# A change to a kernel

A Trainium2 kernel in Tile for eight cores. Each change is traced through the code before it is run; then its result is given, and at the end why.

## The inputs

From the reference program:

~~~python
kernel_name = 'mk_prb_d1_jaxref_r8_0222c1'
~~~

The reference program's inputs, by name, type and shape, before any split over the cores:

~~~text
L0_attn_q_input: bfloat16 [4, 512, 256]
L0_attn_Wq: bfloat16 [256, 256]
L0_attn_bq: bfloat16 [256]
L0_attn_Wk: bfloat16 [16, 256]
L0_attn_bk: bfloat16 [16]
L0_attn_Wv: bfloat16 [16, 256]
L0_attn_bv: bfloat16 [16]
L0_attn_Wo: bfloat16 [256, 256]
L0_attn_bo: bfloat16 [256]
L0_ffn_w_router: bfloat16 [256, 32]
L0_ffn_corr_bias: bfloat16 [32]
L0_ffn_gate_w: bfloat16 [32, 256, 176]
L0_ffn_up_w: bfloat16 [32, 256, 176]
L0_ffn_down_w: bfloat16 [32, 176, 256]
L0_ffn_sh_gate_w: bfloat16 [256, 352]
L0_ffn_sh_up_w: bfloat16 [256, 352]
L0_ffn_sh_down_w: bfloat16 [352, 256]
~~~

## The kernel

This version passes the check below.

~~~python
import concourse.bass as bass
import concourse.tile as tile
from concourse import mybir
from concourse.masks import make_identity
BF = mybir.dt.bfloat16
F32 = mybir.dt.float32
ALU = mybir.AluOpType
ACT = mybir.ActivationFunctionType
AX = mybir.AxisListType
T = 512
NT = 4
D = 256
E = 32
EL = 16
M = 176
NH = 8
JG = 11
JR = 2 * JG
JT = JR + 2
SAFE2 = 4900.0
ALL8 = [list(range(8))]
PE, DVE, ACTE, POOL, SP = (mybir.EngineType.PE, mybir.EngineType.DVE, mybir.EngineType.Activation, mybir.EngineType.Pool, mybir.EngineType.SP)
def input_shard_spec():
    b = ("core_a", "core_b")
    return {
        "L0_attn_q_input": (b, None, None),
        "L0_attn_Wq": ("hbm", None),
        "L0_attn_bq": ("hbm",),
        "L0_attn_Wo": (None, "hbm"),
        "L0_ffn_gate_w": ("hbm", None, None),
        "L0_ffn_up_w": ("hbm", None, None),
        "L0_ffn_down_w": ("hbm", None, None),
        "L0_ffn_sh_gate_w": (None, "hbm"),
        "L0_ffn_sh_up_w": (None, "hbm"),
        "L0_ffn_sh_down_w": ("hbm", None),
    }
def kernel(tc, ins, outs):
    nc = tc.nc
    out = outs[0]
    x_d = ins["L0_attn_q_input"]
    with (
        tc.sbuf_pool(name="const", bufs=1) as cp,
        tc.sbuf_pool(name="wts", bufs=1) as wp,
        tc.sbuf_pool(name="act", bufs=1) as ap,
        tc.sbuf_pool(name="small", bufs=1) as sp,
        tc.sbuf_pool(name="work", bufs=4) as kp,
        tc.manual_schedule(),
    ):
        x_sb = ap.tile([128, NT, D], BF, name="x_sb")
        xr = x_d[0, :, :].rearrange("(n p) d -> p n d", p=128)
        wq_sb = wp.tile([128, D], BF, name="wq_sb")
        wkv_sb = wp.tile([32, D], BF, name="wkv_sb")
        wr = wp.tile([128, 2, E], BF, name="wr")
        gw = wp.tile([128, 2, EL + 1, M], BF, name="gw")
        uw = wp.tile([128, 2, EL + 1, M], BF, name="uw")
        dw = wp.tile([128, JT, D], BF, name="dw")
        cbias = wp.tile([128, E], BF, name="cbias")
        wo_sb = wp.tile([128, 2, 128], BF, name="wo_sb")
        bo_b = wp.tile([128, D], BF, name="bo_b")
        nc.sync.dma_start(out=x_sb[:, 0:2, :], in_=xr[:, 0:2, :])
        nc.scalar.dma_start(out=x_sb[:, 2:4, :], in_=xr[:, 2:4, :])
        nc.sync.dma_start(out=wq_sb[:], in_=ins["L0_attn_Wq"][:, :])
        nc.scalar.dma_start(out=wkv_sb[0:16, :], in_=ins["L0_attn_Wk"][:, :])
        nc.gpsimd.dma_start(out=wkv_sb[16:32, :], in_=ins["L0_attn_Wv"][:, :])
        nc.scalar.preload_act_table_set("natural_log_exp_and_others")
        nc.sync.dma_start(out=gw[:, :, EL, :], in_=ins["L0_ffn_sh_gate_w"][:, :].rearrange("(p k) m -> p k m", k=2))
        nc.sync.dma_start(out=uw[:, :, EL, :], in_=ins["L0_ffn_sh_up_w"][:, :].rearrange("(p k) m -> p k m", k=2))
        for g in range(2):
            for w, nm in ((gw, "L0_ffn_gate_w"), (uw, "L0_ffn_up_w")):
                for k in range(2):
                    nc.sync.dma_start(out=w[:, k, g * 8 : (g + 1) * 8, :],
                                      in_=ins[nm][g * 8 : (g + 1) * 8, :, :].rearrange("e (p k) m -> k p e m", k=2)[k])
        for g in range(2):
            nc.sync.dma_start(out=dw[:, g * JG : (g + 1) * JG, :],
                              in_=ins["L0_ffn_down_w"][g * 8 : (g + 1) * 8, :, :].rearrange("e m h -> (e m) h").rearrange("(p j) h -> p j h", j=JG))
        nc.sync.dma_start(out=dw[:, JR, :], in_=ins["L0_ffn_sh_down_w"][0:128, :])
        nc.sync.dma_start(out=dw[0:48, JR + 1, :], in_=ins["L0_ffn_sh_down_w"][128:176, :])
        wqT = wp.tile([128, 2, 2, 4, 32], BF, name="wqT")
        wkT = wp.tile([128, 2, 4, 32], BF, name="wkT")
        wvT = wp.tile([128, 2, 17], BF, name="wvT")
        bq_r = wp.tile([1, 2, 4, 32], BF, name="bq_r")
        bk_r = wp.tile([1, 4, 32], BF, name="bk_r")
        bv_r = wp.tile([1, 17], BF, name="bv_r")
        ones = cp.tile([128, 128], BF, name="ones")
        eps = sp.tile([128, 1], F32, name="eps")
        nc.vector.memset(ones[:], 1.0)
        nc.vector.memset(wqT[:], 0.0)
        nc.vector.memset(bq_r[:], 0.0)
        nc.vector.memset(bk_r[:], 0.0)
        nc.vector.memset(bv_r[:], 1.0)
        nc.vector.memset(bk_r[:, :, 16:17], 1.0)
        nc.vector.memset(eps[:], 1e-5)
        nc.vector.memset(wkT[:], 0.0)
        nc.vector.memset(wvT[:], 0.0)
        kz = ap.tile([128, 4, T], BF, name="kz")
        nc.vector.memset(kz[:], 0.0)
        ident = cp.tile([128, 128], BF, name="ident")
        make_identity(nc, ident[:])
        nc.gpsimd.dma_start(out=bq_r[:, :, :, 0:16], in_=ins["L0_attn_bq"][:].rearrange("(o s j d) -> o (s j) d", o=1, s=2, j=4))
        nc.gpsimd.dma_start(out=bk_r[:, :, 0:16], in_=ins["L0_attn_bk"][:].unsqueeze(0).unsqueeze(0).broadcast_to([1, 4, 16]))
        nc.gpsimd.dma_start(out=bv_r[:, 0:16], in_=ins["L0_attn_bv"][:].unsqueeze(0))
        nc.gpsimd.dma_start(out=wr[:], in_=ins["L0_ffn_w_router"][:, :].rearrange("(p k) e -> p k e", k=2))
        nc.gpsimd.dma_start(out=cbias[:], in_=ins["L0_ffn_corr_bias"][:].partition_broadcast(128))
        hsel = sp.tile([128, 4], BF, name="hsel")
        with nc.allow_low_precision("0 / 1 sums"):
            nc.vector.tensor_reduce(out=hsel[:], in_=ident[:].rearrange("p (j d) -> p j d", d=32), axis=AX.X, op=ALU.add)
        nmask = cp.tile([128, 128], F32, name="nmask")
        nc.gpsimd.memset(nmask[:], 0.0)
        nc.gpsimd.affine_select(out=nmask[:], in_=nmask[:], pattern=[[-1, 128]], base=0, channel_multiplier=1,
                                compare_op=ALU.is_gt, fill=-1e30)
        mpad = ap.tile([128, NT, 4, 32], BF, name="mpad")
        nc.gpsimd.memset(mpad[:], 0.0)
        nc.gpsimd.dma_start(out=wo_sb[:], in_=ins["L0_attn_Wo"][:, :].rearrange("(n p) h -> p n h", p=128))
        nc.gpsimd.dma_start(out=bo_b[:], in_=ins["L0_attn_bo"][:].partition_broadcast(128))
        shw = wp.tile([128, 2, 112], BF, name="shw")
        nc.gpsimd.memset(shw[:, :, 48:64], 0.0)
        nc.gpsimd.tensor_copy(out=shw[:, :, 0:48], in_=gw[:, :, EL, 128:176])
        nc.gpsimd.tensor_copy(out=shw[:, :, 64:112], in_=uw[:, :, EL, 128:176])
        pid = nc.gpsimd.partition_id()
        e_lo = (pid % 2) * EL
        stats = sp.tile([128, NT, 6], F32, name="stats")
        mv = sp.tile([128, NT, 2], F32, name="mv")
        rstd = sp.tile([128, NT], F32, name="rstd")
        xn = ap.tile([128, NT, D], BF, name="xn")
        xnT = ap.tile([128, 2, T], BF, name="xnT")
        xT = ap.tile([128, 2, T], BF, name="xT")
        qT = ap.tile([128, 2, T], BF, name="qT")
        sq = ap.tile([128, 3, T], BF, name="sq")
        v1 = ap.tile([128, NT, 17], BF, name="v1")
        woT = wp.tile([128, D], BF, name="woT")
        bcol = sp.tile([128, 3], F32, name="bcol")
        lgs = sp.tile([128, NT + 1, E], F32, name="lgs")
        flag = sp.tile([128, 1], mybir.dt.int32, name="flag")
        at = ap.tile([128, NT, 128], BF, name="at")
        hT = ap.tile([128, JT, T], BF, name="hT")
        cB = ap.tile([128, 2, T], BF, name="cB")
        mrow = sp.tile([128, NT, 4], F32, name="mrow")
        with tc.psum_pool(name="ps_p", bufs=1) as pp:
            xn_ps = [pp.tile([128, 2, 2, 128], BF, name=f"xn_ps{m}") for m in range(2)]
            w_ps = pp.tile([128, 2, 256], BF, name="w_ps")
            xt_ps = [pp.tile([128, 2, 2, 128], BF, name="xt_ps0", tag="w0")]
            warm = pp.tile([128, T], F32, name="warm")
            xt_ps.append(pp.tile([128, 2, 2, 128], BF, name="xt_ps1", tag="w1"))
            m_ps = pp.tile([128, T], F32, name="m_ps")
            k_ps = pp.tile([128, T], F32, name="k_ps")
            lg = m_ps[:, 0 : (NT + 1) * E].rearrange("p (n e) -> p n e", e=E)
            v_ps = m_ps[:, 192 : 192 + NT * 17].rearrange("p (n d) -> p n d", d=17)
            b_ps = m_ps[:, 300:303]
            wz = wqT[:, 0:2].rearrange("p k s j d -> p (k s j d)")
            def warmup(n):
                for i in range(n):
                    nc.tensor.matmul(warm[:], lhsT=ones[:], rhs=ones[:].unsqueeze(1).broadcast_to([128, 4, 128]), start=True, stop=True)
            def xt(m):
                for n in (2 * m, 2 * m + 1):
                    for k in range(2):
                        nc.tensor.transpose(xt_ps[m][:, n % 2, k, :], x_sb[:, n, k::2], ident[:])
            def xtcopy(m):
                nc.scalar.copy(out=xT[:, :, m * 256 : (m + 1) * 256].rearrange("p k (n t) -> p n k t", n=2), in_=xt_ps[m][:])
            def rs(m):
                r2 = rstd[:, 2 * m : 2 * m + 2]
                nc.scalar.activation(out=r2, in_=mv[:, 2 * m : 2 * m + 2, 1], func=ACT.Ln, bias=eps[:])
                nc.scalar.activation(out=r2, in_=r2, func=ACT.Exp, scale=-0.5)
            def xnorm(m):
                for n in (2 * m, 2 * m + 1):
                    nc.vector.tensor_scalar(out=xn[:, n, :], in0=x_sb[:, n, :], scalar1=mv[:, n, 0:1], scalar2=rstd[:, n : n + 1],
                                            op0=ALU.subtract, op1=ALU.mult)
            def xnt(m):
                for n in (2 * m, 2 * m + 1):
                    for k in range(2):
                        nc.tensor.transpose(xn_ps[m][:, n % 2, k, :], xn[:, n, k::2], ident[:])
                (nc.vector.tensor_copy if m else nc.scalar.copy)(
                    out=xnT[:, :, m * 256 : (m + 1) * 256].rearrange("p k (n t) -> p n k t", n=2), in_=xn_ps[m][:])
            warmup(5)
            for m in range(2):
                for n in (2 * m, 2 * m + 1):
                    nc.vector.bn_stats(out=stats[:, n, :], in_=x_sb[:, n, :])
                for n in (2 * m, 2 * m + 1):
                    nc.vector.bn_aggr(out=mv[:, n, :], in_=stats[:, n, :])
            xt(0)
            rs(0)
            xtcopy(0)
            warmup(1)
            for k in range(2):
                nc.tensor.transpose(w_ps[:, k, 0:128], wq_sb[:, k::2], ident[:])
                nc.tensor.transpose(w_ps[:, k, 128:160], wkv_sb[:, k::2], ident[0:32, 0:32])
            xt(1)
            rs(1)
            xtcopy(1)
            xnorm(0)
            xnorm(1)
            nc.vector.tensor_copy(out=wkT[:, :, :, 0:16], in_=w_ps[:, :, 128:144].unsqueeze(2).broadcast_to([128, 2, 4, 16]))
            nc.vector.tensor_copy(out=wqT[:, :, :, :, 0:16].rearrange("p k s j d -> p k (s j) d"),
                                  in_=w_ps[:, :, 0:128].rearrange("p k (a d) -> p k a d", d=16))
            warmup(1)
            xnt(0)
            nc.scalar.preload_act_table_set("exp_and_others")
            for s in range(2):
                nc.tensor.matmul(b_ps[:, s : s + 1], lhsT=bq_r[:, s, :, :].rearrange("o j d -> o (j d)"), rhs=ones[0:1, 0:1], start=True, stop=True)
            nc.tensor.matmul(b_ps[:, 2:3], lhsT=bk_r[:].rearrange("o j d -> o (j d)"), rhs=ones[0:1, 0:1], start=True, stop=True)
            xnt(1)
            nc.vector.tensor_copy(out=bcol[:], in_=b_ps)
            nc.vector.tensor_copy(out=wvT[:, :, 0:16], in_=w_ps[:, :, 144:160])
            q_ps = [pp.tile([128, T], F32, name=f"q_ps{s}", tag=f"w{s}") for s in range(2)]
            for k in range(2):
                nc.tensor.matmul(k_ps[:], lhsT=wkT[:, k, :, :].rearrange("p j d -> p (j d)"), rhs=xnT[:, k, :], start=(k == 0), stop=(k == 1))
            for s in range(2):
                for k in range(2):
                    nc.tensor.matmul(q_ps[s][:], lhsT=wqT[:, k, s, :, :].rearrange("p j d -> p (j d)"), rhs=xnT[:, k, :], start=(k == 0), stop=(k == 1))
            def kcopy(j, lo, hi):
                p = slice(32 * j, 32 * j + 32)
                if j < 2:
                    nc.scalar.activation(out=kz[p, j, lo:hi], in_=k_ps[p, lo:hi], func=ACT.Identity, bias=bcol[p, 2:3])
                else:
                    nc.vector.tensor_scalar(out=kz[p, j, lo:hi], in0=k_ps[p, lo:hi], scalar1=bcol[p, 2:3], scalar2=None, op0=ALU.add)
            def qcopy(s):
                nc.vector.tensor_scalar(out=qT[:, s, :], in0=q_ps[s][:], scalar1=bcol[:, s : s + 1], scalar2=0.25, op0=ALU.add, op1=ALU.mult)
            def square(i, t):
                nc.vector.tensor_tensor(out=sq[:, i, :], in0=t, in1=t, op=ALU.mult)
            kcopy(0, 0, 128)
            kcopy(1, 0, 128)
            qcopy(0)
            kcopy(0, 128, T)
            kcopy(1, 128, T)
            qcopy(1)
            for n in range(NT):
                for k in range(2):
                    nc.tensor.matmul(v_ps[:, n, :], lhsT=xnT[:, k, n * 128 : (n + 1) * 128], rhs=wvT[:, k, :], start=(k == 0), stop=False)
                nc.tensor.matmul(v_ps[:, n, :], lhsT=ones[0:1, :], rhs=bv_r[:], start=False, stop=True)
            for k in range(2):
                nc.tensor.matmul(lg[:, NT, :], lhsT=ones[:], rhs=wr[:, k, :], start=(k == 0), stop=(k == 1))
            for n in range(NT):
                for k in range(2):
                    nc.tensor.matmul(lg[:, n, :], lhsT=xT[:, k, n * 128 : (n + 1) * 128], rhs=wr[:, k, :], start=(k == 0), stop=(k == 1))
            nc.vector.tensor_copy(out=v1[:], in_=v_ps)
            nc.vector.tensor_copy(out=lgs[:], in_=lg)
            square(0, qT[:, 0, :])
            square(1, qT[:, 1, :])
            square(2, kz[:, 0, :])
            kcopy(2, 0, T)
            kcopy(3, 0, T)
        with (
            tc.psum_pool(name="ps_st", bufs=2, reuse_waits="tile") as pst,
            tc.psum_pool(name="ps_f", bufs=3, reuse_waits="tile") as pf,
            tc.psum_pool(name="ps_o", bufs=1, reuse_waits="tile") as po,
        ):
            KB = ((0,), (1, 3), (2,))
            UW = (512, 512, 256)
            qTf = qT[:].rearrange("p s t -> p (s t)")
            def scores(u, s):
                pair, i = divmod(u, 3)
                st = pst.tile([128, 2, T], F32, name="st", tag="st")
                for hh in range(2):
                    j = (2 * pair + hh) % 4
                    c = 0
                    for sb in KB[i]:
                        w = T - 128 * sb
                        nc.tensor.matmul(st[:, hh, c : c + w], lhsT=kz[:, j, sb * 128 : (sb + 1) * 128], rhs=qTf[:, bass.ds(s * T + sb * 128, w)],
                                         start=True, stop=True, skip_group_check=True)
                        c += w
                return st
            pu = {}
            def newp(u):
                i = u % 3
                pu[u] = kp.tile([128, 2, UW[i]], BF, name=f"p{i}", tag=f"p{i}", bufs=3)
            def expo(u, st):
                nc.scalar.activation(out=pu[u][:], in_=st[:, :, 0 : UW[u % 3]], func=ACT.Exp)
            def mask(u):
                c = 0
                for sb in KB[u % 3]:
                    d = pu[u][:, :, c : c + 128]
                    nc.gpsimd.affine_select(out=d, in_=d, pattern=[[0, 2], [1, 128]], base=0, channel_multiplier=-1,
                                            compare_op=ALU.is_gt, fill=0.0)
                    c += T - 128 * sb
            def pv(h, o):
                pair, hh = divmod(h, 2)
                for n in range(NT):
                    for sb in range(n + 1):
                        p = pu[3 * pair + (0, 1, 2, 1)[sb]]
                        c = (384 if sb == 3 else 0) + (n - sb) * 128
                        nc.tensor.matmul(o[:, h % 4, n, :], lhsT=p[:, hh, c : c + 128], rhs=v1[:, sb, :], start=(sb == 0), stop=(sb == n))
            def norm(s, o):
                den = kp.tile([128, 4, NT, 1], F32, name="den")
                nc.vector.tensor_scalar(out=den[:], in0=o[:, :, :, 16:17], scalar1=1e-37, scalar2=None, op0=ALU.max)
                nc.vector.reciprocal(out=den[:], in_=den[:])
                nc.vector.tensor_tensor(out=at[:, :, bass.ds(s * 64, 64)].rearrange("p n (h d) -> p h n d", d=16), in0=o[:, :, :, 0:16],
                                        in1=den[:].broadcast_to([128, 4, NT, 16]), op=ALU.mult)
            def row_max(s):
                for n in range(NT):
                    w = (n + 1) * 128
                    nh = min(4, T // w)
                    for j in range(0, 4, nh):
                        t = pf.tile([128, T], F32, name="s_ps", tag="f")
                        tv = t[:, 0 : nh * w].rearrange("p (j s) -> p j s", j=nh)
                        nc.tensor.matmul(tv, lhsT=qTf[:, bass.ds(s * T + n * 128, 128)], rhs=kz[:, j : j + nh, 0:w], start=True, stop=True)
                        nc.vector.tensor_tensor(out=tv[:, :, w - 128 : w], in0=tv[:, :, w - 128 : w],
                                                in1=nmask[:].unsqueeze(1).broadcast_to([128, nh, 128]), op=ALU.add)
                        nc.vector.tensor_reduce(out=mrow[:, n, j : j + nh], in_=tv, axis=AX.X, op=ALU.max, negate=True)
                    if n == 0:
                        nc.vector.memset(mrow[0:1, 0, :], 0.0)
                    nc.vector.tensor_copy(out=mpad[:, n, :, 16:17], in_=mrow[:, n, :].unsqueeze(2))
                t = pf.tile([128, T], BF, name="m_ps", tag="f")
                for n in range(NT):
                    nc.tensor.transpose(t[:, n * 128 : (n + 1) * 128], mpad[:, n, :, :].rearrange("p j d -> p (j d)"), ident[:])
                qs = qTf[:, bass.ds(s * T, T)]
                nc.vector.tensor_tensor(out=qs, in0=qs, in1=t[:], op=ALU.add)
            def bound():
                qn = po.tile([128, NT, 3, 4], F32, name="qn_ps", tag="o")
                for n in range(NT):
                    for s in (0, 1):
                        nc.tensor.matmul(qn[:, n, s, :], lhsT=sq[:, s, n * 128 : (n + 1) * 128], rhs=hsel[:], start=True, stop=True)
                    nc.tensor.matmul(qn[:, n, 2, 0:1], lhsT=sq[:, 2, n * 128 : (n + 1) * 128], rhs=ones[:, 0:1], start=True, stop=True)
                b2 = sp.tile([128, 2], BF, name="b2")
                nc.vector.tensor_reduce(out=b2[:, 0:1], in_=qn[:, :, 0:2, :], axis=AX.XYZ, op=ALU.max)
                nc.vector.tensor_reduce(out=b2[:, 1:2], in_=qn[:, :, 2, 0:1], axis=AX.XY, op=ALU.max)
                yield
                br = po.tile([128, 2, 128], F32, name="br_ps", tag="o")
                for a in range(2):
                    nc.tensor.matmul(br[0:1, a, :], lhsT=b2[:, a : a + 1], rhs=ident[:], start=True, stop=True)
                b1 = sp.tile([128, 3], F32, name="b1")
                nc.vector.tensor_reduce(out=b1[0:1, 0:2], in_=br[0:1, :, :], axis=AX.X, op=ALU.max)
                nc.vector.tensor_tensor(out=b1[0:1, 2:3], in0=b1[0:1, 0:1], in1=b1[0:1, 1:2], op=ALU.mult)
                nc.vector.tensor_scalar(out=flag[0:1, :], in0=b1[0:1, 2:3], scalar1=SAFE2, scalar2=None, op0=ALU.is_le)
                yield
            r1 = sp.tile([128, NT, E], F32, name="r1")
            msk = sp.tile([128, NT, E], F32, name="msk")
            sc = sp.tile([128, NT, E], F32, name="sc")
            sfc = sp.tile([128, NT, E], F32, name="sfc")
            cmb = sp.tile([128, NT, EL], BF, name="cmb")
            def router():
                nc.gpsimd.tensor_tensor(out=r1[:], in0=lgs[:, NT, :].unsqueeze(1).broadcast_to([128, NT, E]),
                                                in1=mv[:, :, 0:1].broadcast_to([128, NT, E]), op=ALU.mult)
                nc.gpsimd.tensor_tensor(out=r1[:], in0=lgs[:, 0:NT, :], in1=r1[:], op=ALU.subtract)
                nc.gpsimd.tensor_tensor(out=r1[:], in0=r1[:], in1=rstd[:].unsqueeze(2).broadcast_to([128, NT, E]), op=ALU.mult)
                yield
                nc.scalar.activation(out=sc[:], in_=r1[:], func=ACT.Exp, scale=-1.0)
                yield
                nc.gpsimd.tensor_scalar(out=sc[:], in0=sc[:], scalar1=1.0, scalar2=None, op0=ALU.add)
                nc.vector.reciprocal(out=sc[:], in_=sc[:])
                nc.gpsimd.tensor_tensor(out=sfc[:], in0=sc[:], in1=cbias[:].unsqueeze(1).broadcast_to([128, NT, E]), op=ALU.add)
                yield
                v4 = sfc[:].rearrange("p n (g a b) -> p (n g) a b", a=2, b=2)
                mx = sp.tile([128, NT * 8, 2], F32, name="mx")
                mn = sp.tile([128, NT * 8, 2], F32, name="mn")
                gs = sp.tile([128, NT * 8], F32, name="gs")
                nc.vector.tensor_tensor(out=mx[:], in0=v4[:, :, :, 0], in1=v4[:, :, :, 1], op=ALU.max)
                nc.vector.tensor_tensor(out=mn[:], in0=v4[:, :, :, 0], in1=v4[:, :, :, 1], op=ALU.min)
                nc.vector.tensor_tensor(out=mn[:], in0=mx[:], in1=mn[:], op=ALU.add)
                nc.vector.tensor_tensor(out=gs[:], in0=mx[:, :, 0], in1=mx[:, :, 1], op=ALU.add)
                nc.vector.tensor_tensor(out=mn[:, :, 0], in0=mn[:, :, 0], in1=mn[:, :, 1], op=ALU.max)
                nc.vector.tensor_tensor(out=gs[:], in0=gs[:], in1=mn[:, :, 0], op=ALU.max)
                yield
                t8 = sp.tile([128, NT, 8], F32, name="t8")
                for n in range(NT):
                    nc.vector.max(out=t8[:, n, :], in_=gs[:, n * 8 : (n + 1) * 8])
                pen = sp.tile([128, NT, 8], F32, name="pen")
                gs3 = gs[:].rearrange("p (n g) -> p n g", g=8)
                nc.vector.tensor_tensor(out=pen[:], in0=gs3, in1=t8[:, :, 3:4].broadcast_to([128, NT, 8]), op=ALU.is_lt)
                yield
                nc.vector.scalar_tensor_tensor(
                    out=msk[:].rearrange("p n (g a) -> p (n g) a", a=4),
                    in0=pen[:].rearrange("p n g -> p (n g)").unsqueeze(2).broadcast_to([128, NT * 8, 4]), scalar=-1e30,
                    in1=sfc[:].rearrange("p n (g a) -> p (n g) a", a=4), op0=ALU.mult, op1=ALU.add)
                t8b = sp.tile([128, NT, 8], F32, name="t8b")
                for n in range(NT):
                    nc.vector.max(out=t8b[:, n, :], in_=msk[:, n, :])
                nc.vector.tensor_tensor(out=msk[:], in0=msk[:], in1=t8b[:, :, 5:6].broadcast_to([128, NT, E]), op=ALU.is_ge)
                yield
            def cols(w, jt, k):
                if jt < JR:
                    g, j = divmod(jt, JG)
                    return w[:, k, g * 8 : (g + 1) * 8, :].rearrange("p e m -> p (e m)")[:, j::JG]
                return w[:, k, EL, 0:128]
            def gate_up(jt, pool, tag):
                g = pool.tile([128, T], F32, name="g_ps", tag=tag)
                if jt == JT - 1:
                    for k in range(2):
                        nc.tensor.matmul(g[0:112, :], lhsT=shw[:, k, :], rhs=xnT[:, k, :], start=(k == 0), stop=(k == 1))
                    yield g, None
                    yield g[0:48, :], g[64:112, :]
                    return
                for k in range(2):
                    nc.tensor.matmul(g[:], lhsT=cols(gw, jt, k), rhs=xnT[:, k, :], start=(k == 0), stop=(k == 1))
                yield g, None
                u = pool.tile([128, T], F32, name="u_ps", tag=tag)
                for k in range(2):
                    nc.tensor.matmul(u[:], lhsT=cols(uw, jt, k), rhs=xnT[:, k, :], start=(k == 0), stop=(k == 1))
                yield g[:], u[:]
            def early_tanh(jt, g):
                r = 128 if jt < JT - 1 else 48
                e = kp.tile([128, T], F32, name="eg", tag="eg", bufs=2)
                nc.scalar.activation(out=e[0:r, :], in_=g, func=ACT.Tanh, scale=0.5)
                return e[0:r, :]
            def early_mul(jt, e, g, u):
                r = 128 if jt < JT - 1 else 48
                nc.vector.scalar_tensor_tensor(out=e, in0=e, scalar=1.0, in1=g, op0=ALU.add, op1=ALU.mult)
                nc.vector.scalar_tensor_tensor(out=hT[0:r, jt, :], in0=e, scalar=0.5, in1=u, op0=ALU.mult, op1=ALU.mult)
            def attend(units, set_of, fill=None):
                o = None
                for u in range(units + 3):
                    if u < units:
                        st = scores(u, set_of(u))
                        newp(u)
                        expo(u, st)
                        mask(u)
                    if fill:
                        fill(u)
                    if u >= 5 and (u - 5) % 3 == 0:
                        pair = (u - 5) // 3
                        if pair % 2 == 0:
                            o = po.tile([128, 4, NT, 17], F32, name="o_ps", tag="o")
                        for h in (2 * pair, 2 * pair + 1):
                            pv(h, o)
                        if pair % 2:
                            norm(set_of(3 * pair), o)
            gens, rt, bd = {}, router(), bound()
            def gate(jt):
                gens[jt] = gate_up(jt, pf, "f")
                next(gens[jt])
            def up(jt):
                g, u = next(gens[jt])
                early_mul(jt, early_tanh(jt, g), g, u)
            STEPS = {
                0: (lambda: next(rt),),
                1: (lambda: gate(JR),),
                2: (lambda: up(JR), lambda: next(rt)),
                3: (lambda: next(bd), lambda: gate(JR + 1), lambda: up(JR + 1), lambda: next(rt)),
                4: (lambda: next(bd), lambda: gate(0), lambda: next(rt)),
                5: (lambda: up(0),),
                6: (lambda: gate(1), lambda: next(rt)),
                7: (lambda: up(1), lambda: next(rt)),
                9: (lambda: gate(2),),
                10: (lambda: up(2),),
                11: (lambda: gate(3), lambda: up(3)),
                12: (lambda: gate(4), lambda: up(4)),
            }
            def fill(u):
                for step in STEPS.get(u, ()):
                    step()
            attend(12, lambda u: u // 6, fill)
            safe = nc.values_load(flag[0:1, 0:1], engines=(PE, DVE, ACTE, POOL, SP), min_val=0, max_val=1)
            with tc.If(safe < 1, preferred_fallthrough_block=False):
                with tc.For_i(0, 2) as s:
                    row_max(s)
                    attend(6, lambda u: s)
        xb = ap.tile([128, NT, D], F32, name="xb")
        cx = sp.tile([128, NT, EL, 16], BF, name="cx")
        nc.gpsimd.tensor_tensor(out=cmb[:], in0=msk[:, :, bass.ds(e_lo, EL)], in1=sc[:, :, bass.ds(e_lo, EL)], op=ALU.mult)
        nc.gpsimd.tensor_copy(out=cx[:], in_=cmb[:].unsqueeze(3).broadcast_to([128, NT, EL, 16]))
        for n in range(NT):
            nc.gpsimd.tensor_tensor(out=xb[:, n, :], in0=x_sb[:, n, :], in1=bo_b[:], op=ALU.add)
        atT = ap.tile([128, NT, 128], BF, name="atT")
        po_sb = ap.tile([128, NT, D], BF, name="po_sb")
        every = ap.tile([128, NT, 8, D], BF, name="every")
        fin = ap.tile([128, NT, 4, D], BF, name="fin")
        out_r = out[:, :, :].rearrange("b (n p) d -> n p b d", p=128)
        with tc.psum_pool(name="ps_gu", bufs=7, reuse_waits="tile") as pg, tc.psum_pool(name="ps_x", bufs=1, reuse_waits="tile") as px:
            def rows(jt):
                gen = gate_up(jt, pg, "gu")
                next(gen)
                g, u = next(gen)
                sg = kp.tile([128, T], BF, name="sg")
                nc.scalar.activation(out=sg[:], in_=g, func=ACT.Silu)
                nc.vector.tensor_tensor(out=hT[:, jt, :], in0=u, in1=sg[:], op=ALU.mult)
            def weigh(j0, j1):
                n = j1 - j0
                nc.vector.tensor_tensor(out=hT[:, j0:j1, :], in0=hT[:, j0:j1, :],
                                        in1=cB[:, j0 // JG, :].unsqueeze(1).broadcast_to([128, n, T]), op=ALU.mult)
            WEIGH = {8: (0, 2), 9: (2, 4), 10: (4, 6), 11: (6, 8), 12: (8, 10), 13: (10, 11), 15: (11, 13), 16: (13, 15),
                     18: (15, 17), 20: (17, 19), 21: (19, 22)}
            for jt in range(5, JR):
                rows(jt)
                if jt == 5:
                    t = px.tile([128, D], BF, name="tpo", tag="x")
                    for k in range(2):
                        nc.tensor.transpose(t[:, k * 128 : (k + 1) * 128], wo_sb[:, k, :], ident[:])
                    nc.scalar.copy(out=woT[:], in_=t[:])
                if jt in (6, 7):
                    t = px.tile([128, T], BF, name="cb_ps", tag="x")
                    for n in range(NT):
                        nc.tensor.transpose(t[:, n * 128 : (n + 1) * 128],
                                            cx[:, n, (jt - 6) * 8 : (jt - 5) * 8, :].rearrange("p e r -> p (e r)"), ident[:])
                    nc.scalar.copy(out=cB[:, jt - 6, :], in_=t[:])
                if jt == 8:
                    t = px.tile([128, T], BF, name="at_ps", tag="x")
                    for n in range(NT):
                        nc.tensor.transpose(t[:, n * 128 : (n + 1) * 128], at[:, n, :], ident[:])
                    nc.scalar.copy(out=atT[:].rearrange("p n t -> p (n t)"), in_=t[:])
                if jt in WEIGH:
                    weigh(*WEIGH[jt])
            with tc.collective(replica_groups=ALL8, shared_outs=[every[:]], sems=4) as cc:
                def finish(n):
                    cc.wait_inc(cc.sems[n], 16, acquire=[every[:, n, :, :]])
                    ev = every[:, n, :, :].rearrange("p (b two) d -> p b two d", two=2)
                    for i, q in enumerate((nc.sync, nc.scalar)):
                        b = slice(2 * i, 2 * i + 2)
                        nc.vector.tensor_tensor(out=fin[:, n, b, :], in0=ev[:, b, 0, :], in1=ev[:, b, 1, :], op=ALU.add)
                        q.dma_start(out=out_r[n][:, b, :], in_=fin[:, n, b, :])
                for n in range(NT):
                    ts = slice(n * 128, (n + 1) * 128)
                    y = pg.tile([128, D], F32, name="y_ps", tag="gu")
                    nc.tensor.matmul(y[:], lhsT=atT[:, n, :], rhs=woT[:], start=True, stop=False)
                    for i, jt in enumerate((JR, JR + 1, *range(JR))):
                        r = 128 if jt < JT - 1 else 48
                        nc.tensor.matmul(y[:], lhsT=hT[0:r, jt, ts], rhs=dw[0:r, jt, :], start=False, stop=(i == JT - 1))
                    nc.vector.scalar_tensor_tensor(out=po_sb[:, n, :], in0=xb[:, n, :], scalar=0.5, in1=y[:], op0=ALU.mult, op1=ALU.add)
                    cc.remote_dma_broadcast_einops(every[:, n, :, :], po_sb[:, n, :], remote_sem=cc.sems[n], repeat="R p f -> S p R f")
                    if n:
                        finish(n - 1)
                finish(NT - 1)
~~~

## The check

Each version is built for the chip and then run in the instruction-level simulator with its race detector on. The run must end, and the outputs must be finite and agree with the reference within bounds. A version can fail by a data race, a semaphore race, a deadlock, NaN or inf, wrong values, a read of memory that it has not written, or a refusal by the build. The simulator fills memory that was never written with NaN and refuses most reads of bytes that still belong to an earlier tile. Tile gives a tile its slot at its first write; tiles of one tag take their slots in the order in which the code first writes them, while other ready work may be reordered; a deadlock over slots is found when the kernel is built.

## Change 1, to the kernel above

~~~diff
--- before.py
+++ after.py
@@ -332,10 +332,9 @@
                 nc.gpsimd.tensor_tensor(out=r1[:], in0=lgs[:, 0:NT, :], in1=r1[:], op=ALU.subtract)
                 nc.gpsimd.tensor_tensor(out=r1[:], in0=r1[:], in1=rstd[:].unsqueeze(2).broadcast_to([128, NT, E]), op=ALU.mult)
                 yield
-                nc.scalar.activation(out=sc[:], in_=r1[:], func=ACT.Exp, scale=-1.0)
-                yield
-                nc.gpsimd.tensor_scalar(out=sc[:], in0=sc[:], scalar1=1.0, scalar2=None, op0=ALU.add)
-                nc.vector.reciprocal(out=sc[:], in_=sc[:])
+                nc.scalar.activation(out=sc[:], in_=r1[:], func=ACT.Tanh, scale=0.5)
+                yield
+                nc.gpsimd.tensor_scalar(out=sc[:], in0=sc[:], scalar1=0.5, scalar2=0.5, op0=ALU.mult, op1=ALU.add)
                 nc.gpsimd.tensor_tensor(out=sfc[:], in0=sc[:], in1=cbias[:].unsqueeze(1).broadcast_to([128, NT, E]), op=ALU.add)
                 yield
                 v4 = sfc[:].rearrange("p n (g a b) -> p (n g) a b", a=2, b=2)
@@ -423,15 +422,15 @@
                 0: (lambda: next(rt),),
                 1: (lambda: gate(JR),),
                 2: (lambda: up(JR), lambda: next(rt)),
-                3: (lambda: next(bd), lambda: gate(JR + 1), lambda: up(JR + 1), lambda: next(rt)),
-                4: (lambda: next(bd), lambda: gate(0), lambda: next(rt)),
-                5: (lambda: up(0),),
-                6: (lambda: gate(1), lambda: next(rt)),
-                7: (lambda: up(1), lambda: next(rt)),
-                9: (lambda: gate(2),),
-                10: (lambda: up(2),),
-                11: (lambda: gate(3), lambda: up(3)),
-                12: (lambda: gate(4), lambda: up(4)),
+                3: (lambda: gate(JR + 1), lambda: up(JR + 1), lambda: next(rt)),
+                4: (lambda: next(bd),),
+                5: (lambda: gate(0),),
+                6: (lambda: up(0),),
+                7: (lambda: next(bd),),
+                8: (lambda: gate(1),),
+                9: (lambda: up(1),),
+                11: (lambda: gate(2), lambda: up(2)),
+                12: (lambda: gate(3), lambda: up(3)),
             }
             def fill(u):
                 for step in STEPS.get(u, ()):
@@ -444,8 +443,6 @@
                     attend(6, lambda u: s)
         xb = ap.tile([128, NT, D], F32, name="xb")
         cx = sp.tile([128, NT, EL, 16], BF, name="cx")
-        nc.gpsimd.tensor_tensor(out=cmb[:], in0=msk[:, :, bass.ds(e_lo, EL)], in1=sc[:, :, bass.ds(e_lo, EL)], op=ALU.mult)
-        nc.gpsimd.tensor_copy(out=cx[:], in_=cmb[:].unsqueeze(3).broadcast_to([128, NT, EL, 16]))
         for n in range(NT):
             nc.gpsimd.tensor_tensor(out=xb[:, n, :], in0=x_sb[:, n, :], in1=bo_b[:], op=ALU.add)
         atT = ap.tile([128, NT, 128], BF, name="atT")
@@ -461,32 +458,36 @@
                 sg = kp.tile([128, T], BF, name="sg")
                 nc.scalar.activation(out=sg[:], in_=g, func=ACT.Silu)
                 nc.vector.tensor_tensor(out=hT[:, jt, :], in0=u, in1=sg[:], op=ALU.mult)
-            def weigh(j0, j1):
-                n = j1 - j0
-                nc.vector.tensor_tensor(out=hT[:, j0:j1, :], in0=hT[:, j0:j1, :],
-                                        in1=cB[:, j0 // JG, :].unsqueeze(1).broadcast_to([128, n, T]), op=ALU.mult)
-            WEIGH = {8: (0, 2), 9: (2, 4), 10: (4, 6), 11: (6, 8), 12: (8, 10), 13: (10, 11), 15: (11, 13), 16: (13, 15),
-                     18: (15, 17), 20: (17, 19), 21: (19, 22)}
-            for jt in range(5, JR):
+            def weigh(j0, j1, n):
+                ts = slice(n * 128, (n + 1) * 128)
+                nc.vector.tensor_tensor(out=hT[:, j0:j1, ts], in0=hT[:, j0:j1, ts],
+                                        in1=cB[:, j0 // JG, ts].unsqueeze(1).broadcast_to([128, j1 - j0, 128]), op=ALU.mult)
+            WEIGH = {15: (0, 6), 16: (6, JG), 18: (JG, 17), 20: (17, 19), 21: (19, 22)}
+            for jt in range(4, JR):
                 rows(jt)
-                if jt == 5:
+                if jt == 4:
                     t = px.tile([128, D], BF, name="tpo", tag="x")
                     for k in range(2):
                         nc.tensor.transpose(t[:, k * 128 : (k + 1) * 128], wo_sb[:, k, :], ident[:])
                     nc.scalar.copy(out=woT[:], in_=t[:])
-                if jt in (6, 7):
+                if jt in (6, 7, 8):
+                    next(rt)
+                if jt == 8:
+                    nc.gpsimd.tensor_tensor(out=cmb[:], in0=msk[:, :, bass.ds(e_lo, EL)], in1=sc[:, :, bass.ds(e_lo, EL)], op=ALU.mult)
+                    nc.gpsimd.tensor_copy(out=cx[:], in_=cmb[:].unsqueeze(3).broadcast_to([128, NT, EL, 16]))
+                if jt in (12, 13):
                     t = px.tile([128, T], BF, name="cb_ps", tag="x")
                     for n in range(NT):
                         nc.tensor.transpose(t[:, n * 128 : (n + 1) * 128],
-                                            cx[:, n, (jt - 6) * 8 : (jt - 5) * 8, :].rearrange("p e r -> p (e r)"), ident[:])
-                    nc.scalar.copy(out=cB[:, jt - 6, :], in_=t[:])
-                if jt == 8:
+                                            cx[:, n, (jt - 12) * 8 : (jt - 11) * 8, :].rearrange("p e r -> p (e r)"), ident[:])
+                    nc.scalar.copy(out=cB[:, jt - 12, :], in_=t[:])
+                if jt == 6:
                     t = px.tile([128, T], BF, name="at_ps", tag="x")
                     for n in range(NT):
                         nc.tensor.transpose(t[:, n * 128 : (n + 1) * 128], at[:, n, :], ident[:])
                     nc.scalar.copy(out=atT[:].rearrange("p n t -> p (n t)"), in_=t[:])
                 if jt in WEIGH:
-                    weigh(*WEIGH[jt])
+                    weigh(*WEIGH[jt], 0)
             with tc.collective(replica_groups=ALL8, shared_outs=[every[:]], sems=4) as cc:
                 def finish(n):
                     cc.wait_inc(cc.sems[n], 16, acquire=[every[:, n, :, :]])
@@ -502,6 +503,10 @@
                     for i, jt in enumerate((JR, JR + 1, *range(JR))):
                         r = 128 if jt < JT - 1 else 48
                         nc.tensor.matmul(y[:], lhsT=hT[0:r, jt, ts], rhs=dw[0:r, jt, :], start=False, stop=(i == JT - 1))
+                    if n < 2:
+                        for m in ((1,), (2, 3))[n]:
+                            weigh(0, JG, m)
+                            weigh(JG, JR, m)
                     nc.vector.scalar_tensor_tensor(out=po_sb[:, n, :], in0=xb[:, n, :], scalar=0.5, in1=y[:], op0=ALU.mult, op1=ALU.add)
                     cc.remote_dma_broadcast_einops(every[:, n, :, :], po_sb[:, n, :], remote_sem=cc.sems[n], repeat="R p f -> S p R f")
                     if n:
~~~

### Trace

1. The diff, in order.
   - Router: `sc` comes from Tanh with scale 0.5, then a Pool `tensor_scalar` multiply-add; the reciprocal is gone.
   - `STEPS`: `next(rt)` stays at units 0, 2 and 3. `next(bd)` moves from 3 and 4 to 4 and 7. Gates 0 to 3 are respaced and gate 4 leaves. PSUM tags touched are `"f"` (3 slots) and `"o"` (1 slot).
   - `cmb` and `cx` move from before the row loop into jt 8.
   - `weigh` takes a token block `n`; `WEIGH` starts at jt 15; the row loop starts at 4.
   - Tag `"x"` now serves `tpo` at 4, `at_ps` at 6 and `cb_ps` at 12 and 13. `next(rt)` runs at 6, 7 and 8.
   - Output loop: `weigh` for block 1 after y of n=0, and for blocks 2 and 3 after y of n=1.

2. Router arithmetic. 0.5·tanh(x/2)+0.5 equals 1/(1+exp(-x)), so `sc` keeps its meaning. The table set loaded is `"exp_and_others"`; the Trainium skill's ScalarE page lists tanh in it, and `early_tanh` already uses Tanh there. `sc[:]` is SBUF fp32 and both scalars are immediates, so Pool touches no PSUM. The absolute error is a few fp32 ulps near 0.5. A changed choice would need scores almost tied, and nothing printed suggests that.

3. Does the router generator run to its last segment? It has six yields: after `r1`, the activation, `sfc`, `gs`, `pen` and `msk`. Calls are at units 0, 2 and 3, then jt 6, 7 and 8, which makes six. The sixth writes the final `msk` through `op=ALU.is_ge`, and only afterwards, in the same jt 8 trip, does `cmb` read `msk` and `sc`. No StopIteration is raised, because six calls meet six yields. `mx`, `mn`, `gs`, `t8`, `pen` and `t8b` live in `sp`, which is still open there.

4. Which hT rows are produced, and by whom? Early: JR at units 1 and 2, JR+1 at 3, jt 0 at 5 and 6, jt 1 at 8 and 9, jt 2 at 11, jt 3 at 12. Late: `range(4, JR)` gives 4 to 21. All 24 rows are produced once. For tag `"f"`, one gate/up pair is open at a time, at most two of three slots, and each pair completes before the next gate. That closes the `"f"` question.

5. Tag `"o"` in `po`, `bufs=1`. Writers in code order, with `attend(12, ...)` running u from 0 to 14:
   - u=4: `fill(4)` runs `bound()` to its first yield. `qn` takes the slot; the two reductions into `b2` are its last readers, both in this segment.
   - u=5: (5-5)%3=0, pair 0, `o = po.tile(... tag="o")`; `pv(0, o)` and `pv(1, o)` write it after `qn` is released.
   - u=6: no `"o"` use.
   - u=7: `fill(7)` runs `next(bd)`, so `br = po.tile([128, 2, 128], F32, name="br_ps", tag="o")`, and the PE is given `nc.tensor.matmul(br[0:1, a, :], ...)`.
   - u=8: (8-5)%3=0, pair 1, odd, so no new tile: `pv(2, o)` and `pv(3, o)` write the tile of u=5, then `norm(set_of(3), o)` reads it on the Vector engine.
   - u=11: pair 2 takes a new `o`; u=14 writes pair 3 and normalises.

6. Does pair 0's tile still own the slot when `br` is first written? Its last accessors are in `norm` at u=8, after `br` in the code. `o` is 4·4·17·4 = 1088 bytes per partition and `br` is 2·128·4 = 1024, so either fits one bank, but there is only one slot. `br` therefore needs the release of `o`, and that release depends on `norm`, which depends on `pv(2, o)` and `pv(3, o)`. These matmuls stand on the PE after the `br` matmul.

7. Could the PE run `pv(2, o)` ahead of `br`? The whole body is under `tc.manual_schedule()`, whose definition is not printed; its name points to instructions kept as written. The Trainium skill's TensorE page says that MATMULs stay in program order and only LDWEIGHTS is pulled ahead, so the hardware does not break the cycle. A scheduler free to move ready work could place the u=8 products before `br`, since no data links them. That freedom is the one thing that could close this; nothing printed in the body grants it, and the hand-laid `STEPS` table likely counts on written order being kept.

8. Check against the passing layout: `next(bd)` at 3 and 4 put both `qn` and `br` before `o` at u=5. `br`'s readers, up to the `b1` reduction, all preceded the first pv. The tag there ran strictly one tile after another; after the change the lifetimes read `qn`, o-begin, `br`, o-end. The sequence was serial before and is nested now.

9. The remaining `"o"` user: `attend(6, ...)` inside the `If` takes o at u=5 and ends at u=8 with no `fill`, so it is serial. `flag` is written at u=7, before `values_load`, so its reader stays behind its writer.

10. Tag `"x"`: `tpo`, `at_ps` and the two `cb_ps` are each evacuated by a `nc.scalar.copy` in the same trip. `at` is complete by the end of `attend`, before jt 6. `cx` is written at jt 8 and read at jt 12 and 13; slices `(jt - 12) * 8` give 0:8 and 8:16, right for EL=16.

11. `weigh`. Block 0: jt 15 covers 0–6, 16 covers 6–11, 18 covers 11–17, 20 covers 17–19, 21 covers 19–22. These are contiguous, each written already (19–22 after `rows(21)`), and none crosses JG=11, so `j0 // JG` is the right plane. `cB` plane 0 is ready from jt 12 and plane 1 from 13. Block 1 is weighed after y of n=0, before y of n=1 reads it; blocks 2 and 3 after y of n=1. Each block is weighed once, and the shared rows 22 and 23 never. `cB[:, 0, ts]` broadcast to [128, 11, 128] matches `hT[:, 0:11, ts]`. No wrong value arises here.

12. Output loop: the added Vector work lies between y's matmuls and the `po_sb` read; tag `"gu"` has seven slots, so y's longer life costs no cycle. The remote-DMA semaphores and `finish` are unchanged.

13. Weighing. The only fault found is the nested lifetime in tag `"o"`: `br` at u=7 waits for a slot whose holder is finished only by later instructions on the same PE order. It is independent of data and would be met at build, before any value is computed. The doubt is whether the scheduler may move the u=8 products ahead of `br`. The forecast is a slot deadlock found when the kernel is built.

Verdict before the run: it deadlocks (chance of passing: 10 in 100).

### Result

The version deadlocked.

~~~text
concourse.bass_interp.DeadlockException: Deadlock detected!
Tile br_ps_455 (needed by I-456, InstMatmult from kernel.py::318) is waiting for a slot of tag 'o' of pool 'ps_o' (bufs=1); all of that tag's slots are held by o_ps_412.
If the tiles on a line above must be live at the same time, raise bufs= for their tag or give some of them another tag.
Core 0, ins I-457, InstMatmult from kernel.py::318 deadlocked waiting for instruction I-456, InstMatmult from kernel.py::318 to start in instruction I-457
Core 0, ins I-459, InstTensorReduce from kernel.py::320 deadlocked waiting for instruction I-457, InstMatmult from kernel.py::318 to complete in instruction I-459
Core 0, ins I-459, InstTensorReduce from kernel.py::320 deadlocked waiting for instruction I-456, InstMatmult from kernel.py::318 to complete in instruction I-459
Core 0, ins I-460, InstTensorTensor from kernel.py::321 deadlocked waiting for instruction I-459, InstTensorReduce from kernel.py::320 to complete in instruction I-460
Core 0, ins I-461, InstTensorScalarPtr from kernel.py::322 deadlocked waiting for instruction I-460, InstTensorTensor from kernel.py::321 to complete in instruction I-461
Core 0, ins I-463, InstMatmult from kernel.py::257 deadlocked waiting for instruction I-457, InstMatmult from kernel.py::318 to start in instruction I-463
Core 0, ins I-464, InstMatmult from kernel.py::257 deadlocked waiting for instruction I-463, InstMatmult from kernel.py::257 to start in instruction I-464
Core 0, ins I-466, InstActivation from kernel.py::266 deadlocked waiting for instruction I-464, InstMatmult from kernel.py::257 to complete in instruction I-466
Core 0, ins I-466, InstActivation from kernel.py::266 deadlocked waiting for instruction I-463, InstMatmult from kernel.py::257 to complete in instruction I-466
Core 0, ins I-467, InstTensorScalarAffineSelect from kernel.py::271 deadlocked waiting for instruc
~~~

## Trying a fix

Step 6 found this: `br_ps_455`, needed by matmul I-456, waits for the one slot of tag `"o"`, held by `o_ps_412`. I-463, at line 257, queues behind I-457, so order is kept. Unit 10 lies between `norm` at 8 and the next `o` at 11.

~~~diff
--- before.py
+++ after.py
@@ -427,7 +427,7 @@
                 5: (lambda: gate(0),),
                 6: (lambda: up(0),),
-                7: (lambda: next(bd),),
                 8: (lambda: gate(1),),
                 9: (lambda: up(1),),
+                10: (lambda: next(bd),),
                 11: (lambda: gate(2), lambda: up(2)),
                 12: (lambda: gate(3), lambda: up(3)),
~~~

Tag `"o"` becomes serial: `qn` at 4, `o` from 5 to 8, `br` at 10, `o` from 11 to 14. All work that releases each holder is earlier in the code. `flag` is still written before `values_load`, and `b2` is a separate tile kept until then. No space is added. The remaining risk is a fault the deadlock hid, in the Tanh scores or the token-block weighing; both traced clean. Chance of passing: 88 in 100.

The patched version passed the check.

The pass confirms that `br_ps` gets the slot at unit 10, with the router, spacing and token-block `weigh` of the change kept; it proves none of those hunks alone, and the patched version was not run on a chip. The patch cures the fault for the check. It gives up the unit 7 place: `flag` is written three units later. Moving that call to unit 9, or to unit 4 as a second `next(bd)`, would by the same listing also keep the lifetimes apart; neither was run.

## Why change 1 failed

The rule comes from the code and the message: with `bufs=1`, a tile's first write waits until the holder's last use is done, so that use must not stand behind the new tile's write in the kept order. Before the change, `next(bd)` at units 3 and 4 put both tiles of `bound()` ahead of unit 5, where `attend` first takes the tag. After it, the first write of `br_ps` stands at unit 7, while the `o_ps` tile of unit 5 is still to be used by `pv(2, o)`, `pv(3, o)` and `norm` at unit 8, whose matmuls stand behind that write.

On a chip. The build stops while the instructions are being ordered, so no program exists and nothing reaches a chip.

The trace in hindsight. The forecast was right. Steps 5 to 8 decided it, and they hold: they ran the units by hand and found one tile's first write inside another's span.

Step 7 left one doubt, whether ready work might move `pv` ahead of `br`; its reading of `tc.manual_schedule()` rested on the name, since the definition is not printed. The failing run settles it for this case: later matmuls wait on I-457, so order was kept. Step 13 named no second fault. The failing run computed no values, so it said nothing of the `weigh` blocks or the router change; the patched version keeps both and passed.

To carry over. When a change moves generator steps among the units of a hand-ordered schedule, list the first write and last use of every tile of each one-slot tag in the new order, and check that no tile's first write falls inside another's span.
